# A change to a kernel

A Trainium2 kernel in raw Bass for eight cores. Each change is traced through the code before it is run; then its result is given, and at the end why.

## The inputs

From the reference program:

~~~python
kernel_name = 'mk_prb_d1_jaxref_2048_4c14d1'
~~~

The reference program's inputs, by name, type and shape, before any split over the cores:

~~~text
L0_attn_hidden_states: float32 [8, 2048, 2048]
L0_attn_in_proj_w: float32 [8192, 2048]
L0_attn_conv_w: float32 [4096, 4]
L0_attn_conv_b: float32 [4096]
L0_attn_x_proj_w: float32 [160, 4096]
L0_attn_dt_proj_w: float32 [4096, 128]
L0_attn_dt_proj_b: float32 [4096]
L0_attn_A_log: float32 [4096, 16]
L0_attn_D: float32 [4096]
L0_attn_out_proj_w: float32 [2048, 4096]
L0_ffn_W_g: float32 [8192, 2048]
L0_ffn_W_u: float32 [8192, 2048]
L0_ffn_W_d: float32 [2048, 8192]
~~~

## The kernel

This version passes the check below. Parts that the changes do not touch are left out, as marked.

~~~python
import contextlib
import numpy as np
import concourse.bass as bass
import concourse.mybir as mybir
from concourse.bass_utils import run_bass_kernel_spmd
F32 = mybir.dt.float32
BF16 = mybir.dt.bfloat16
FP8 = mybir.dt.float8e4
AF = mybir.ActivationFunctionType
ALU = mybir.AluOpType
AX = mybir.AxisListType
L = 2048
# ... lines 13 to 15 left out
H = 8192
T = 512
NC = L // T
NT = 16
KD = D // 128
KDI = DI // 128
KH = H // 128
SL = 4 * KDI
G = NC * SL
MAGIC = 12582912.0
# ... lines 26 to 36 stand in the diff
def due(ph, g):
    kind, c, s0, n, items, i0 = ph
    return max(0, min(items, ((g - s0 + 1) * items) // n))
def work(g):
    return [(ph[0], ph[1], ph[5] + i) for ph in PHASES if ph[2] <= g < ph[2] + ph[3]
            for i in range(due(ph, g - 1), due(ph, g))]
# ... lines 43 to 58 stand in the diff
    return [("dt", 0, g // 4 + 2)] if g % 4 == 3 and g // 4 + 2 < NC * KDI else []
def in_end(c):
# ... lines 61 to 67 stand in the diff
    order = list(range(6))
    queue = []
    state = {"piece": 0}
    def release(item):
        kind, c, i = item
# ... lines 73 to 79 stand in the diff
            return "dlt", i + 1
        if kind == "z":
            return "ze", 4 * i + c + 1
        return "xe", c * KDI + i + 1
    def add(item, allowed):
# ... lines 85 to 90 stand in the diff
            if b in used:
                need[used[b][0]] = max(need.get(used[b][0], 0), used[b][1])
            used[b] = release(item)
# ... lines 94 to 101 stand in the diff
    for i in range(2):
        add(("dt", 0, i), range(6))
    for g in range(G):
        now = projecting(g)
        if now and now[0] not in xpw:
# ... lines 107 to 116 stand in the diff
    return QUEUE.index(item) == QUEUE.index(last) + k
_CACHE = {}
def build_program():
    nc = bass.Bass("TRN2", target_bir_lowering=False)
    def dram_in(name, shape):
        return nc.dram_tensor(name, shape, F32, kind="ExternalInput").ap()
    def dram(name, shape, dt):
        return nc.dram_tensor(name, shape, dt, kind="Internal").ap()
    xrow = dram_in("xrow", [NT, 128, D])
    xcol = dram_in("xcol", [KD, 128, L])
    win = dram_in("win", [64, 128, 2048])
    wx = dram_in("wx", [KDI, 128, 160])
    wdt = dram_in("wdt", [KDI, 128, 128])
    wo = dram_in("wo", [16, 2, 128, 2048])
    wgu = dram_in("wgu", [KH, 128, 4096])
# ... lines 132 to 137 left out
    outT = nc.dram_tensor("outT", [128, KD, L], F32, kind="ExternalOutput").ap()
    xnsp = dram("xnsp", [NC, 128, KD * T], BF16)
    qsp = dram("qsp", [NC, 128, KD * T], BF16)
    xsp = dram("xsp", [NC * KDI, 128, T], BF16)
    zsp = dram("zsp", [NC * KDI, 128, T], BF16)
    bcsp = dram("bcsp", [NC, 32, T], BF16)
    ygsp = dram("ygsp", [NC, 128, KDI * T], BF16)
# ... lines 145 to 159 stand in the diff
        s_ygl = [S[f"ygl{i}"] for i in range(4)]
        s_bt = [S[f"bt{i}"] for i in range(4)]
        s_ct = [S[f"ct{i}"] for i in range(4)]
        s_yg = [S[f"yg{i}"] for i in range(2)]
# ... lines 164 to 170 stand in the diff
            return ctx.enter_context(nc.sbuf_tensor(name, shape, dt))
        a_sb = sb("a_sb", [128, KDI, DS], F32)
        convw_sb = sb("convw_sb", [128, KDI, 4], F32)
        convb_sb = sb("convb_sb", [128, KDI], F32)
# ... lines 175 to 181 stand in the diff
        bt = sb("bt", [128, DS, T], BF16)
        ctab = sb("ctab", [128, DS, T], BF16)
# ... lines 184 to 195 stand in the diff
        xcl = sb("xcl", [128, 3, T], BF16)
        zl = sb("zl", [128, 2, T], BF16)
        delta = sb("delta", [128, 2, T], BF16)
        sptmp = sb("sptmp", [128, T], F32)
        dxb = sb("dxb", [128, T], BF16)
        ygt = sb("ygt", [128, 2, T], BF16)
        tmp = sb("tmp", [128, 4, T], F32)
        pb = [ctx.enter_context(nc.psum_tensor(f"pb{i}", [128, 512], F32)) for i in range(8)]
        block = ctx.enter_context(nc.Block())
        ring8 = ring[:].rearrange("p a b -> p (a b)").bitcast(FP8).rearrange("p (a b) -> p a b", a=4)
# ... lines 206 to 208 left out
        pf = pch[:].rearrange("p a b -> p (a b)")
        zs = tmp[:].rearrange("p a b -> p (a b)").bitcast(BF16).rearrange("p (a b) -> p a b", b=T)
# ... lines 211 to 219 left out
        stat = lnf[:, 0:11 * NT].rearrange("p (a b) -> p a b", b=NT)
        magg = lnf[:, 176:208].rearrange("p (a b) -> p a b", b=2)
        bnb = lnf[:, 208:304].rearrange("p (a b) -> p a b", b=24)
        def bcs(c):
            return xcs[0:32, (KDI * c + 29) % 3, :]
        def st(j, k):
            return stat[:, j, 4 * k:4 * k + 4]
        def stt(j, tt):
            return stat[:, j, tt:tt + 1]
        def wait_piece(e, item):
            e.wait_ge(S["piece"], FIRST[item] + PIECES[item[0]])
        def stored(e, lanes, n):
            e.wait_ge(lanes[n % len(lanes)], 16 * (n // len(lanes) + 1))
        @block.sync
        def _(e):
            for dst, src in ((a_sb, alog), (convw_sb, convw), (convb_sb, convb), (dtb_sb, dtb), (d_sb, dvec)):
                e.dma_start(out=dst[:], in_=src).then_inc(S["const"], 16)
            def load_rows(tt):
                if tt >= 8:
                    e.wait_ge(S["tq"], tt - 7)
                    e.wait_ge(S["xn"], tt - 7)
                e.dma_start(out=xr_all[:, tt % 8, :], in_=xrow[tt]).then_inc(S[f"xr{tt % 8}"], 16)
            def load_sign(n):
                if n >= 2:
                    e.wait_ge(S["sgn"], n - 1)
                src = (wgu[n // 4][:, (n % 4) * 1024:(n % 4 + 1) * 1024] if n < 256 else
                       wd[(n - 256) // 8][:, (n % 8) * 1024:(n % 8 + 1) * 1024])
                e.dma_start(out=sgf[:, n % 2, :], in_=src).then_inc(s_sld[n % 2], 16)
            def store_sign(n):
# ... lines 249 to 255 stand in the diff
                    e.dma_start(out=xnsp[c], in_=xnbuf[:].rearrange("p a b -> p (a b)")).then_inc(S["xnst"], 16)
                e.dma_start(out=qsp[c], in_=qbuf[:].rearrange("p a b -> p (a b)")).then_inc(S["qst"], 16)
            def load_xall(c):
                e.wait_ge(S["xnst"], 16 * c)
                e.wait_ge(S["xn"], NT)
                e.wait_ge(S["tq"], NT)
                e.dma_start(out=pf[:, xall[c] * T:(xall[c] + KD) * T], in_=xnsp[c]).then_inc(S[f"xa{c}"], 16)
            def store_x(n):
                e.wait_ge(S["xs"], n + 1)
                e.dma_start(out=xsp[n], in_=xcs[:, n % 3, :]).then_inc(s_xst[n % 3], 16)
            def load_xc(i):
                if i >= 3:
                    e.wait_ge(S["y"], i - 2)
                stored(e, s_xst, i)
                e.dma_start(out=xcl[:, i % 3, :], in_=xsp[i]).then_inc(s_xl[i % 3], 16)
            def load_res(n):
                c, out, m = n // 32, (n % 32) // 16, n % 16
                if n >= 2:
                    e.wait_ge(S["evict"], n - 1)
                if m < 2 and not out:
                    e.wait_ge(S["p"], KH * (c + 1))
                if out:
                    stored(e, s_stg, n - 16)
                src = part[c, m] if out else xcol[m][:, c * T:(c + 1) * T]
                e.dma_start(out=res[n % 2], in_=src).then_inc(s_res[n % 2], 16)
            def store_stage(n):
                c, out, m = n // 32, (n % 32) // 16, n % 16
                e.wait_ge(S["evict"], n + 1)
                dst = outT[:, m, c * T:(c + 1) * T] if out else part[c, m]
                e.dma_start(out=dst, in_=stg[n % 2]).then_inc(s_stg[n % 2], 16)
            def tables_b(c, q):
                if c == 0:
                    e.wait_ge(S["qst"], 16 * NC)
# ... lines 289 to 293 left out
            def tables_c(c, q):
                if c == 0:
                    e.wait_ge(S["xnst"], 16 * (NC - 1))
# ... lines 297 to 307 left out
            load_sign(0)
            load_sign(1)
            store_ln(0)
            for j in range(KDI):
# ... lines 312 to 326 left out
                if j == KDI - 1:
                    for n in range(EARLY_SIGNS):
                        load_sign(n + 2)
                        store_sign(n)
                if j >= 1:
                    store_x(j - 1)
            store_x(KDI - 1)
# ... lines 334 to 338 left out
            for g in range(G + 4):
                c, i, q = g // SL, g // 4, g % 4
                if q == 3 and 1 <= i <= NC * KDI:
                    j = i - 1
# ... lines 343 to 359 stand in the diff
                    if i >= 2:
# ... lines 361 to 374 stand in the diff
                    for qq in range(4):
                        if g == SL * cc - 4 + qq:
                            tables_b(cc, qq)
                        if g == SL * cc - 2 + qq:
                            tables_c(cc, qq)
            load_res(112)
            load_res(113)
            for m in range(16):
                store_stage(112 + m)
# ... lines 384 to 388 left out
        def _(e):
            tmpI = sptmp[:, 0:128]
            e.iota(tmpI, [[-1, 128]], base=0, channel_multiplier=1,
                   allow_small_or_imprecise_dtypes=True).then_inc(S["iota"], 1)
            def load_wdt(i):
                if i >= 4:
# ... lines 395 to 406 stand in the diff
                dst = ring8[:, n % 4, :] if f8 else ring[:, n % 4, :]
                e.dma_start(out=dst, in_=src).then_inc(s_w[n % 4], 16)
            def load_act(kind, c):
                if kind == "xn":
                    wait_piece(e, ("gu", c - 2, KH - 1))
                    e.wait_ge(S["xnst"], 16 * c)
                    src = xnsp[c]
                else:
                    wait_piece(e, ("z", 3, 31) if c == 0 else ("in", c + 1, KDI - 1) if c < 3 else ("gu", 2, KH - 1))
                    e.wait_ge(S["qst"], 16 * (c + 1))
# ... lines 417 to 450 stand in the diff
                load_item(("x0", 0, j))
            for g in range(G):
                if g % 4 == 0 and g // 4 + 4 < NC * KDI:
                    load_wdt(g // 4 + 4)
                for item in work(g):
                    load_item(item)
                    if item[0] == "z":
                        continue
                    if follows(item, ("z", 3, 31), 4):
                        load_act("q", 0)
                    for c in range(2):
                        if follows(item, ("gu", c, KH - 1), 2):
                            load_act("xn", c + 2)
                        if follows(item, ("in", c + 2, KDI - 1), 3):
                            load_act("q", c + 1)
# ... lines 466 to 476 stand in the diff
            state = {"act": 0}
            def wait_banks(item):
                for name, value in FREED[item]:
                    e.wait_ge(S[name], value)
            def wait_w(n):
                e.wait_ge(s_w[n % 4], 16 * (n // 4 + 1))
            def transposes(tt):
                for h in range(4):
                    n = 4 * tt + h
                    if h == 0:
                        e.wait_ge(S["xn"], tt + 1)
                    if h == 2:
                        e.wait_ge(S["rq"], tt + 1)
                    if n >= 2:
                        e.wait_ge(S["te"], n - 1)
                    src = xntok if h < 2 else xqtok
                    bank = pb[6 + n % 2][:].bitcast(BF16)
                    for k in range(8):
                        m = e.transpose(bank[:, k * 128:(k + 1) * 128],
                                        src[:, ((h % 2) * 8 + k) * 128:((h % 2) * 8 + k + 1) * 128], identb[:])
                    m.then_inc(S["tr"], 1)
            def project_in(item, cols):
                n = FIRST[item]
                wait_banks(item)
                wait_w(n)
                bank = pb[BANKS[item][0]][:]
                for k in range(KD):
                    m = e.matmul(bank, ring[:, n % 4, k * 128:(k + 1) * 128], cols[:, k, :],
                                 start=(k == 0), stop=(k == KD - 1))
                m.then_inc(S["zm" if item[0] == "z" and item[1] < 3 else "piece"], 1)
            def columns(c):
                return pch[:, xall[c]:xall[c] + KD, :]
            def x_proj(n):
                j = n % KDI
                if j == 0 and n > 0:
# ... lines 512 to 520 stand in the diff
                item = ("dt", 0, i)
                if i % KDI == 0:
                    e.wait_ge(S["xpe"], c + 1)
                wait_banks(item)
                e.wait_ge(s_wdt[i % 4], 16 * (i // 4 + 1))
                e.matmul(pb[BANKS[item][0]][:], wdtr[:, i % 4, :], dtlo[:, c % 2, :],
                         start=True, stop=True).then_inc(S["dtp"], 1)
            def states_sum(g):
                i, q = g // 4, g % 4
                if i == 0:
                    e.wait_ge(S["te"], 4 * NT)
# ... lines 532 to 534 left out
                for s in range(4):
                    m = e.matmul(pb[6 + i % 2][:], identb[:], xb[:, g % 3, s, :],
                                 start=(q + s == 0), stop=(q == 3 and s == 3))
# ... lines 538 to 549 stand in the diff
                        e.wait_ge(S["act"], state["act"])
                    project_in(item, act if c > 1 else columns(1))
                elif kind == "gu":
# ... lines 553 to 557 left out
                    for a in range(2):
                        bank = pb[BANKS[item][a]][:]
                        for k in range(KD):
                            o = (a * KD + k) * 128
                            m = e.matmul(bank, ring8[:, n % 4, o:o + 128], act[:, k, :],
                                         start=(k == 0), stop=(k == KD - 1))
                    m.then_inc(S["piece"], 1)
                elif kind == "dn":
# ... lines 566 to 589 stand in the diff
            e.wait_ge(S["te"], 16)
            for j in range(KDI):
                project_in(("x0", 0, j), act)
# ... lines 593 to 600 left out
            for g in range(G):
# ... lines 602 to 605 left out
                for item in work(g):
                    item_work(item)
                for n in x_items(g - 3):
# ... lines 609 to 621 stand in the diff
            e.tensor_scalar(a_flat, a_flat, -1.0, None, ALU.mult).then_inc(S["negA"], 1)
            cw = convw_sb[:].rearrange("p a b -> p (a b)")
            e.tensor_scalar(cw, cw, 0.5, None, ALU.mult)
            e.tensor_scalar(convb_sb[:], convb_sb[:], 0.5, None, ALU.mult).then_inc(S["half"], 1)
            def tile_stats(tt):
# ... lines 627 to 630 left out
                m.then_inc(S["bn"], 1)
                e.reduce_max(stat[:, 0, tt:tt + 1], xr, AX.X)
                e.wait_ge(S["bn"], tt + 1)
                e.bn_aggr(magg[:, tt, :], bnb[:, tt % 4, :])
                e.tensor_reduce(stat[:, 1, tt:tt + 1], xr, AX.X, ALU.min).then_inc(S["stat"], 1)
            def chain(k):
                mean, var = magg[:, 4 * k:4 * k + 4, 0], magg[:, 4 * k:4 * k + 4, 1]
                ch = S["chain"]
                n = 13 * k
                e.wait_ge(S["lnr"], 4 * k + 2)
# ... lines 641 to 648 left out
                e.wait_ge(S["lnr"], 4 * k + 4)
# ... lines 650 to 661 left out
            def quantize(tt):
                t = tln[tt % 2]
                e.wait_ge(S["tq"], tt + 1)
                e.tensor_scalar(t, t, MAGIC, MAGIC + 127.0, ALU.add, ALU.min).then_inc(S["q1"], 1)
                e.wait_ge(S["q1"], tt + 1)
                if tt > 0:
                    e.wait_ge(S["tr"], 4 * tt)
                e.tensor_scalar(xqtok, t, MAGIC - 128.0, MAGIC, ALU.max, ALU.subtract).then_inc(S["q2"], 1)
            def conv(n):
                j = n % KDI
                e.wait_ge(S["xe"], n + 1)
                for tap in range(3):
                    if tap > 0:
                        e.wait_ge(S["conv"], 3 * n + tap)
                    e.scalar_tensor_tensor(cacc[:, n % 2, :], xpre[:, n % 2, tap:tap + T],
                                           convw_sb[:, j, tap:tap + 1], cacc[:, n % 2, :],
                                           ALU.mult, ALU.add).then_inc(S["conv"], 1)
            def delta_sum(i):
                e.wait_ge(S["sp"], 3 * i + 3)
                e.tensor_tensor(delta[:, i % 2, :], delta[:, i % 2, :], sptmp[:], ALU.add).then_inc(S["da"], 1)
# ... lines 682 to 694 left out
            def scan(g):
                c, j, q = g // SL, (g // 4) % KDI, g % 4
                e.wait_ge(S["dbx"], g + 1)
                for s in range(4):
# ... lines 699 to 703 left out
                    m = e.tensor_tensor_scan(xb[:, g % 3, s, :] if c == NC - 1 else d, d, xb[:, g % 3, s, :],
                                             h0, ALU.mult, ALU.add)
                m.then_inc(S["scan"], 1)
            def h_c(g):
# ... lines 708 to 711 left out
                if c < NC - 1:
# ... lines 713 to 716 left out
            def gate(i):
                y = ygt[:, i % 2, :]
                e.wait_ge(S["ns"], 4 * i + 4)
                if i >= 2:
                    stored(e, s_yg, i - 2)
                e.scalar_tensor_tensor(y, xcl[:, i % 3, :], d_sb[:, i % KDI:i % KDI + 1], pb[6 + i % 2][:],
                                       ALU.mult, ALU.add).then_inc(S["y"], 1)
                e.wait_ge(S["y"], i + 1)
                stored(e, s_zl, i)
                e.tensor_tensor(y, y, zl[:, i % 2, :], ALU.mult).then_inc(S["gate"], 1)
            def x_mul(n):
                c = n // KDI
                e.wait_ge(S["xt"], n - KDI * X_TANH[0] + 1)
                e.wait_ge(S["xp"], n - 2)
                stored(e, s_xst, n - 3)
                if n % KDI < 3:
                    e.wait_ge(S["bcst"], 16 * c)
                e.scalar_tensor_tensor(xcs[:, n % 3, :], xpre[:, n % 2, 0:T], 1.0, cacc[:, n % 2, :],
                                       ALU.add, ALU.mult).then_inc(S["xs"], 1)
            def p_mul(u):
                c = u // KH
                item = ("gu", c, u % KH)
                t = tmp[:, u % 3, :]
                e.wait_ge(S["silu"], u + 1)
                if c in GU_TANH:
                    e.scalar_tensor_tensor(t, t, 1.0, pb[BANKS[item][0]][:], ALU.add, ALU.mult).then_inc(S["pt"], 1)
                    e.wait_ge(S["pt"], u + 1)
                if u == 0:
                    wait_piece(e, ("z", 3, 31))
                if u == 48:
                    wait_piece(e, ("in", 1, KDI - 1))
# ... lines 748 to 754 stand in the diff
                    stored(e, s_stg, n - 2)
                if c in GU_TANH and not out:
                    e.scalar_tensor_tensor(stg[n % 2], pb[BANKS[item][0]][:], 0.5, res[n % 2],
                                           ALU.mult, ALU.add).then_inc(S["evict"], 1)
                else:
                    e.tensor_tensor(stg[n % 2], pb[BANKS[item][0]][:], res[n % 2], ALU.add).then_inc(S["evict"], 1)
            for tt in range(4):
                tile_stats(tt)
            chain(0)
# ... lines 764 to 766 left out
            chain(1)
            for j in range(KDI):
# ... lines 769 to 775 left out
                if j in (9, 17):
                    chain(2 if j == 9 else 3)
# ... lines 778 to 780 left out
            e.wait_ge(S["te"], 4 * NT)
            dbx(0)
            for g in range(G + 3):
                q = g % 4
                if g < G:
                    scan(g)
                if 1 <= g <= G:
                    h_c(g - 1)
                if q == 2 and g >= 6:
                    gate((g - 6) // 4)
                if q == 1 and g // 4 + 1 < NC * KDI:
                    delta_sum(g // 4 + 1)
                if q == 3 and g // 4 + 1 < NC * KDI:
                    dx(g // 4 + 1)
# ... lines 795 to 810 stand in the diff
                add_residual(112 + m)
        @block.scalar
# ... lines 813 to 821 stand in the diff
                e.wait_ge(S["stat"], 4 * k + 4)
                e.activation(st(6, k), var, AF.Ln, bias=eps5).then_inc(ln, 1)
                e.wait_ge(ln, 4 * k + 1)
                e.activation(st(2, k), st(6, k), AF.Exp, scale=-0.5).then_inc(ln, 1)
                e.wait_ge(S["chain"], 13 * k + 2)
# ... lines 827 to 829 left out
            def scale_rows(tt):
                e.wait_ge(S["chain"], 13 * (tt // 4) + 13)
                if tt >= 2:
                    e.wait_ge(S["q2"], tt - 1)
                e.activation(tln[tt % 2], xr_all[:, tt % 8, :], AF.Identity, scale=stt(4, tt),
                             bias=stt(8, tt)).then_inc(S["tq"], 1)
            def norm_rows(tt):
                if tt > 0:
                    e.wait_ge(S["tr"], 4 * (tt - 1) + 2)
                e.activation(xntok, xr_all[:, tt % 8, :], AF.Identity, scale=stt(2, tt),
                             bias=stt(7, tt)).then_inc(S["xn"], 1)
            def rescale(tt):
                e.wait_ge(S["q2"], tt + 1)
                e.activation(xqtok, xqtok, AF.Copy, scale=stt(5, tt)).then_inc(S["rq"], 1)
            def evict_transposed(tt):
                c, o = tt // 4, (tt % 4) * 128
                for h in range(4):
                    n = 4 * tt + h
                    e.wait_ge(S["tr"], n + 1)
                    if tt % 4 == 0 and h == 0 and c > 1:
                        e.wait_ge(S["xnst"], 16 * (c - 1))
                    if tt % 4 == 0 and h == 2 and c > 0:
                        e.wait_ge(S["qst"], 16 * c)
                    dst = qbuf if h >= 2 else (act if c == 0 else xnbuf)
                    e.activation(dst[:, (h % 2) * 8:(h % 2 + 1) * 8, o:o + 128],
                                 pb[6 + n % 2][:].bitcast(BF16).rearrange("p (a b) -> p a b", b=128),
                                 AF.Copy).then_inc(S["te"], 1)
            def evict_x(n, bank):
                c, j = n // KDI, n % KDI
                if n >= 2:
# ... lines 860 to 868 stand in the diff
                c = n // KDI
                e.wait_ge(S["conv"], 3 * n + 3)
                if c in X_TANH:
                    e.activation(xpre[:, n % 2, 0:T], cacc[:, n % 2, :], AF.Tanh).then_inc(S["xt"], 1)
                else:
                    if n >= 3:
                        e.wait_ge(S["xp"], n - 2)
                        stored(e, s_xst, n - 3)
                    if c > 0 and n % KDI < 3:
                        e.wait_ge(S["bcst"], 16 * c)
                    e.activation(xcs[:, n % 3, :], cacc[:, n % 2, :], AF.Silu, scale=2.0).then_inc(S["xs"], 1)
            def silu_z(j, c):
# ... lines 881 to 884 left out
                if j >= 2:
                    e.wait_ge(s_zst[c], 16 * (j - 1))
                e.activation(zs[:, (j % 2) * 4 + c, :], pb[BANKS[("z", c, j)][0]][:], AF.Silu).then_inc(S["ze"], 1)
            def evict_proj(c):
                if c > 0:
                    e.wait_ge(S["bcst"], 16 * c)
                e.wait_ge(S["xp"], KDI * (c + 1))
                if c >= 2:
                    e.wait_ge(S["dtp"], KDI * (c - 1))
                e.activation(dtlo[:, c % 2, :], pb[4][:], AF.Copy)
                stored(e, s_xst, KDI * c + 29)
                e.activation(bcs(c), pb[5][0:32, :], AF.Copy).then_inc(S["xpe"], 1)
            def softplus(i):
# ... lines 898 to 903 left out
                v = pb[BANKS[("dt", 0, i)][0]][:]
# ... lines 905 to 911 left out
            def exps(g, s):
# ... lines 913 to 915 left out
                if g >= 2 and s == 0:
                    if (g - 2) // SL < NC - 1:
# ... lines 918 to 924 left out
            def convert(g):
                j, q = (g // 4) % KDI, g % 4
                e.wait_ge(S["scan"], g + 1)
                e.activation(xb[:, g % 3, :, :], dA[:, g % 2, :, :], AF.Copy).then_inc(S["cvt"], 1)
                e.activation(hcar[:, j, 4 * q:4 * q + 4], dA[:, g % 2, :, T - 1], AF.Copy).then_inc(S["hcar"], 1)
            def silu_g(u):
# ... lines 931 to 933 left out
                if u % KH < 3:
                    if c == 0:
                        for cc in range(NC):
                            e.wait_ge(s_zst[cc], 16 * KDI)
                    else:
                        e.wait_ge(S["evict"], 32 * c)
# ... lines 940 to 943 left out
                if c in GU_TANH:
                    e.activation(tmp[:, u % 3, :], pb[BANKS[item][0]][:], AF.Tanh, scale=0.5).then_inc(S["silu"], 1)
                else:
                    e.activation(tmp[:, u % 3, :], pb[BANKS[item][0]][:], AF.Silu).then_inc(S["silu"], 1)
            e.wait_ge(S["const"], 80)
            e.activation(a_flat, a_flat, AF.Exp).then_inc(S["aexp"], 1)
            e.wait_ge(S["half"], 1)
            chain(0)
# ... lines 952 to 960 left out
            chain(1)
            for j in range(KDI):
                if j >= 2:
                    silu_x(j - 2)
                item = ("x0", 0, j)
                wait_piece(e, item)
                evict_x(j, pb[BANKS[item][0]][:])
                if j in (9, 17):
                    chain(2 if j == 9 else 3)
# ... lines 970 to 978 left out
            for n in range(EARLY_SIGNS):
                sign(n)
# ... lines 981 to 984 left out
            e.wait_ge(S["negA"], 1)
            for s in range(4):
                exps(0, s)
# ... lines 988 to 993 stand in the diff
                    xi = ("in", n // KDI, n % KDI)
                    wait_piece(e, xi)
                    evict_x(n, pb[BANKS[xi][0]][:])
                for s in range(4):
                    if s == 2:
                        for n in x_items(g - 2):
                            if n // KDI in X_TANH:
# ... lines 1001 to 1008 stand in the diff
                for n in signs[2:]:
                    sign(n)
                for u in gu_units(g - 1):
                    if u // KH in GU_TANH:
                        silu_g(u)
                for n in x_items(g - 2):
                    if n // KDI not in X_TANH:
                        silu_x(n)
                for j in z_items(g - 1):
                    for cc in range(NC):
                        silu_z(j, cc)
                for u in gu_units(g - 1):
                    if u // KH not in GU_TANH:
                        silu_g(u)
                for cc in range(1, NC):
                    if g == in_end(cc) + 4:
                        evict_proj(cc)
    return nc
def kernel(L0_attn_hidden_states, L0_attn_in_proj_w, L0_attn_conv_w,
# ... lines 1028 to 1041 left out
    win = tiles(L0_attn_in_proj_w, 64, 16).reshape(64, 128, 2048)
    wx = np.ascontiguousarray(f(L0_attn_x_proj_w).T.reshape(KDI, 128, 160))
    wdt = np.ascontiguousarray(f(L0_attn_dt_proj_w).reshape(KDI, 128, 128).transpose(0, 2, 1))
    wo = np.ascontiguousarray(
# ... lines 1046 to 1053 left out
    shared = dict(win=win, wx=wx, wdt=wdt, wo=wo, wgu=wgu, wd=wd,
# ... lines 1055 to 1069 left out
~~~

## The check

Each version is built for the chip and then run in the instruction-level simulator with its race detector on. The run must end, and the outputs must be finite and agree with the reference within bounds. A version can fail by a data race, a semaphore race, a deadlock, NaN or inf, wrong values, a read of memory that it has not written, or a refusal by the build. The simulator fills memory that was never written with NaN and refuses most reads of bytes that still belong to an earlier tile.

## Change 1, to the kernel above

~~~diff
--- before.py
+++ after.py
@@ -26,11 +26,11 @@
 N_PIECE = 384
 EARLY_SIGNS = 4
 PHASES = (
-    ("z", 0, 0, 62, 32, 0),
-    ("in", 1, 62, 36, 32, 0), ("gu", 0, 66, 32, 24, 0), ("gu", 0, 98, 34, 40, 24),
-    ("dn", 0, 132, 34, 16, 0), ("in", 2, 136, 38, 32, 0), ("out", 0, 170, 16, 16, 0), ("gu", 1, 187, 62, 64, 0),
-    ("dn", 1, 249, 36, 16, 0), ("in", 3, 254, 46, 32, 0), ("out", 1, 287, 19, 16, 0), ("gu", 2, 307, 62, 64, 0),
-    ("dn", 2, 369, 29, 16, 0), ("out", 2, 399, 16, 16, 0), ("gu", 3, 416, 62, 64, 0), ("dn", 3, 478, 30, 16, 0),
+    ("z", 0, 0, 60, 64, 0),
+    ("in", 1, 60, 40, 32, 0), ("gu", 0, 63, 37, 22, 0), ("gu", 0, 100, 40, 42, 22),
+    ("dn", 0, 141, 37, 32, 0), ("in", 2, 143, 39, 32, 0), ("out", 0, 179, 16, 32, 0), ("gu", 1, 197, 61, 64, 0),
+    ("dn", 1, 258, 35, 32, 0), ("in", 3, 262, 46, 32, 0), ("out", 1, 294, 19, 32, 0), ("gu", 2, 314, 60, 64, 0),
+    ("dn", 2, 374, 29, 32, 0), ("out", 2, 403, 15, 32, 0), ("gu", 3, 420, 60, 64, 0), ("dn", 3, 480, 31, 32, 0),
 )
 GU_TANH = (0,)
 X_TANH = (1, 2)
@@ -43,16 +43,16 @@
 def x_items(g):
     return [c * KDI + i for kind, c, i in work(g) if kind == "in"]
 def z_items(g):
-    return [i for kind, c, i in work(g) if kind == "z"]
+    return [i // 2 for kind, c, i in work(g) if kind == "z" and i % 2 == 1]
 def gu_units(g):
     return [c * KH + i for kind, c, i in work(g) if kind == "gu"]
 def evictions(g):
-    return [32 * c + (16 if kind == "out" else 0) + i for kind, c, i in work(g)
-            if kind in ("dn", "out")]
+    return [32 * c + (16 if kind == "out" else 0) + i // 2 for kind, c, i in work(g)
+            if kind in ("dn", "out") and i % 2 == 1]
 def signs_due(g):
     if g < 0:
         return EARLY_SIGNS
-    return min(N_PIECE, EARLY_SIGNS + 2 * (g + 1) + max(0, g + 1 - 98))
+    return min(N_PIECE, EARLY_SIGNS + 2 * (g + 1) + max(0, g + 1 - 100))
 def sign_pieces(g):
     return range(signs_due(g - 1), signs_due(g))
 def dt_items(g):
@@ -61,7 +61,9 @@
     return [ph[2] + ph[3] for ph in PHASES if ph[0] == "in" and ph[1] == c][0]
 def projecting(g):
     return [ph[1] for ph in PHASES if ph[0] == "in" and ph[2] <= g <= ph[2] + ph[3] + 5]
-PIECES = {"x0": 1, "z": 1, "in": 1, "gu": 1, "dn": 2, "out": 2, "dt": 0}
+def z_chunks(i):
+    return (0, 1) if i % 2 == 0 else (2, 3)
+PIECES = {"x0": 1, "z": 1, "in": 1, "gu": 1, "dn": 1, "out": 1, "dt": 0}
 def tables():
     first, banks, waits, xpw = {}, {}, {}, {}
     used = {}
@@ -73,7 +75,7 @@
         if kind == "gu":
             return "p", c * KH + i + 1
         if kind in ("dn", "out"):
-            return "evict", 32 * c + (16 if kind == "out" else 0) + i + 1
+            return "evict", 32 * c + (16 if kind == "out" else 0) + i // 2 + 1
         if kind == "x0":
             return "xe", i + 1
         if kind == "dt":
@@ -85,6 +87,11 @@
         kind, c, i = item
         first[item] = state["piece"]
         state["piece"] += (c == 3) if kind == "z" else PIECES[kind]
+        if kind not in ("dt", "x0") and (kind != "z" or c == 3):
+            queue.append(item)
+        if kind in ("dn", "out") and i % 2 == 1:
+            banks[item], waits[item] = banks[(kind, c, i - 1)], []
+            return
         mine = [b for b in order if b in allowed][:2 if kind == "gu" else 1]
         need = {}
         for b in mine:
@@ -94,8 +101,6 @@
             order.remove(b)
             order.append(b)
         banks[item], waits[item] = mine, sorted(need.items())
-        if kind not in ("dt", "x0") and (kind != "z" or c == 3):
-            queue.append(item)
     for j in range(KDI):
         add(("x0", 0, j), range(4))
     used[4] = used[5] = ("xpe", 1)
@@ -107,10 +112,13 @@
             xpw[now[0]] = sorted({used[4], used[5]})
             used[4] = used[5] = ("xpe", now[0] + 1)
         for item in dt_items(g) + work(g):
-            for c in range(4) if item[0] == "z" else (item[1],):
-                add((item[0], c, item[2]), range(4) if now else range(6))
-    for m in range(16):
-        add(("out", 3, m), range(6))
+            if item[0] == "z":
+                for c in z_chunks(item[2]):
+                    add(("z", c, item[2] // 2), range(4) if now else range(6))
+            else:
+                add(item, range(4) if now else range(6))
+    for i in range(32):
+        add(("out", 3, i), range(6))
     return first, banks, waits, xpw, queue
 FIRST, BANKS, FREED, XP_FREED, QUEUE = tables()
 def follows(item, last, k):
@@ -145,15 +153,15 @@
     guf8 = dram("guf8", [KH, 128, 4096], FP8)
     dnf8 = dram("dnf8", [16, 128, 8192], FP8)
     part = dram("part", [NC, 16, 128, T], F32)
-    names = ("const p0 aexp iota negA xr0 xr1 xr2 xr3 xr4 xr5 xr6 xr7 bn stat lnr chain tq q1 q2 rq xn tr te xnst qst wx0 wx1 wx2 wx3 wx4 wx5 "
+    names = ("const p0 aexp iota negA xr0 xr1 xr2 xr3 xr4 xr5 xr6 xr7 bn stat lnr chain tq q1 q2 rq xn tr te xnst qst wx0 wx1 wx2 wx3 "
              "wdt0 wdt1 wdt2 wdt3 w0 w1 w2 w3 piece xe ze xpre conv xs xst0 xst1 xst2 zst0 zst1 zst2 zst3 zm xa1 xa2 xa3 half xt "
              "xp xpe bcst bt0 bt1 bt2 bt3 ct0 ct1 ct2 ct3 dtp dlt sp da dx dbx exp scan cvt hcar hc ns "
-             "y gate yg0 yg1 xl0 xl1 xl2 zl0 zl1 sld0 sld1 sgn sst0 sst1 act ygl0 ygl1 ygl2 ygl3 silu p evict "
-             "pt res0 res1 stg0 stg1 prod halo zero").split()
+             "y gate yg0 yg1 xl0 xl1 xl2 zl0 zl1 sld0 sld1 sgn sst0 sst1 sst2 act ygl0 ygl1 ygl2 ygl3 silu p evict "
+             "pt hr res0 res1 stg0 stg1 prod halo zero").split()
     with contextlib.ExitStack() as ctx:
         S = {n: ctx.enter_context(nc.semaphore("s_" + n)) for n in names}
         s_w = [S[f"w{i}"] for i in range(4)]
-        s_wx = [S[f"wx{i}"] for i in range(6)]
+        s_wx = [S[f"wx{i}"] for i in range(4)]
         s_wdt = [S[f"wdt{i}"] for i in range(4)]
         s_xst = [S[f"xst{i}"] for i in range(3)]
         s_zst = [S[f"zst{i}"] for i in range(4)]
@@ -164,7 +172,7 @@
         s_xl = [S[f"xl{i}"] for i in range(3)]
         s_zl = [S[f"zl{i}"] for i in range(2)]
         s_sld = [S[f"sld{i}"] for i in range(2)]
-        s_sst = [S[f"sst{i}"] for i in range(2)]
+        s_sst = [S[f"sst{i}"] for i in range(3)]
         s_res = [S[f"res{i}"] for i in range(2)]
         s_stg = [S[f"stg{i}"] for i in range(2)]
         def sb(name, shape, dt):
@@ -175,7 +183,7 @@
         dtb_sb = sb("dtb_sb", [128, KDI], F32)
         d_sb = sb("d_sb", [128, KDI], F32)
         hcar = sb("hcar", [128, KDI, DS], F32)
-        halo = sb("halo", [128, 2, KDI, 3], F32)
+        halo = sb("halo", [128, KDI, 3], F32)
         identb = sb("identb", [128, 128], BF16)
         cst = sb("cst", [128, 2], F32)
         dtlo = sb("dtlo", [128, 2, T], BF16)
@@ -184,12 +192,12 @@
         act = sb("act", [128, KD, T], BF16)
         pch = sb("pch", [128, KH, T], BF16)
         ring = sb("ring", [128, 4, 2048], BF16)
-        wxr = sb("wxr", [128, 6, 160], BF16)
+        wxr = sb("wxr", [128, 4, 160], BF16)
         wdtr = sb("wdtr", [128, 4, 128], BF16)
         dA = sb("dA", [128, 2, 4, T], F32)
         xb = sb("xb", [128, 3, 4, T], BF16)
         sgf = sb("sgf", [128, 2, 1024], F32)
-        sg8 = sb("sg8", [128, 2, 1024], FP8)
+        sg8 = sb("sg8", [128, 3, 1024], FP8)
         xpre = sb("xpre", [128, 2, 516], F32)
         cacc = sb("cacc", [128, 2, T], F32)
         xcs = sb("xcs", [128, 3, T], BF16)
@@ -249,7 +257,7 @@
                 e.wait_ge(S["sgn"], n + 1)
                 dst = (guf8[n // 4][:, (n % 4) * 1024:(n % 4 + 1) * 1024] if n < 256 else
                        dnf8[(n - 256) // 8][:, (n % 8) * 1024:(n % 8 + 1) * 1024])
-                e.dma_start(out=dst, in_=sg8[:, n % 2, :]).then_inc(s_sst[n % 2], 16)
+                e.dma_start(out=dst, in_=sg8[:, n % 3, :]).then_inc(s_sst[n % 3], 16)
             def store_ln(c):
                 e.wait_ge(S["te"], 4 * (4 * c + 4))
                 if c > 0:
@@ -343,17 +351,6 @@
                     e.wait_ge(S["gate"], j + 1)
                     e.dma_start(out=ygsp[j // KDI][:, (j % KDI) * T:(j % KDI + 1) * T],
                                 in_=ygt[:, j % 2, :]).then_inc(s_yg[j % 2], 16)
-                if g < G:
-                    for n in sign_pieces(g):
-                        if n + 2 < N_PIECE:
-                            load_sign(n + 2)
-                        store_sign(n)
-                for n in x_items(g - 2):
-                    store_x(n)
-                for j in z_items(g - 1):
-                    for cc in range(NC):
-                        e.wait_ge(S["ze"], 4 * j + cc + 1)
-                        e.dma_start(out=zsp[cc * KDI + j], in_=zs[:, (j % 2) * 4 + cc, :]).then_inc(s_zst[cc], 16)
                 if q == 3 and i + 2 < NC * KDI:
                     load_xc(i + 2)
                 if q == 2 and i < NC * KDI:
@@ -361,14 +358,25 @@
                         e.wait_ge(S["gate"], i - 1)
                     e.wait_ge(s_zst[i // KDI], 16 * (i % KDI + 1))
                     e.dma_start(out=zl[:, i % 2, :], in_=zsp[i]).then_inc(s_zl[i % 2], 16)
-                for n in evictions(g - 2):
-                    store_stage(n)
                 for n in evictions(g - 1):
                     if n % 32 < 2:
                         load_res(n)
                 for n in evictions(g):
                     if n % 32 >= 2:
                         load_res(n)
+                if g < G:
+                    for n in sign_pieces(g):
+                        if n + 2 < N_PIECE:
+                            load_sign(n + 2)
+                        store_sign(n)
+                for n in x_items(g - 3):
+                    store_x(n)
+                for j in z_items(g - 1):
+                    for cc in range(NC):
+                        e.wait_ge(S["ze"], 4 * j + cc + 1)
+                        e.dma_start(out=zsp[cc * KDI + j], in_=zs[:, (j % 2) * 4 + cc, :]).then_inc(s_zst[cc], 16)
+                for n in evictions(g - 2):
+                    store_stage(n)
                 for cc in range(1, NC):
                     if g == in_end(cc) + 6:
                         store_bc(cc)
@@ -395,12 +403,15 @@
                     e.wait_ge(S["dtp"], i - 3)
                 e.dma_start(out=wdtr[:, i % 4, :], in_=wdt[i % KDI]).then_inc(s_wdt[i % 4], 16)
             def load_wx(n):
-                if n >= 6:
-                    e.wait_ge(S["xp"], n - 5)
-                e.dma_start(out=wxr[:, n % 6, :], in_=wx[n % KDI]).then_inc(s_wx[n % 6], 16)
-            def load_wx_behind(n):
-                for k in ([n - 2] if n % KDI >= 2 else []) + ([n - 1, n] if n % KDI == KDI - 1 else []):
-                    load_wx(k)
+                if n >= 4:
+                    e.wait_ge(S["xp"], n - 3)
+                e.dma_start(out=wxr[:, n % 4, :], in_=wx[n % KDI]).then_inc(s_wx[n % 4], 16)
+            count = {"x": 0, "wx": 0}
+            def load_wx_behind(is_x):
+                count["x"] += is_x
+                if count["wx"] < count["x"] and (count["x"] - count["wx"] > 3 or (count["x"] % KDI == 0 and not is_x)):
+                    load_wx(count["wx"])
+                    count["wx"] += 1
             def load_w(n, src, f8=False):
                 if n >= 4:
                     e.wait_ge(S["piece"], n - 3)
@@ -417,34 +428,34 @@
                     src = qsp[c]
                 e.dma_start(out=actf, in_=src).then_inc(S["act"], 16)
             def load_yg(c):
-                wait_piece(e, ("dn", c, 15))
+                wait_piece(e, ("dn", c, 31))
                 for s in range(2):
                     e.wait_ge(s_yg[s], 16 * 16 * (c + 1))
                 for h in range(4):
                     e.dma_start(out=pf[:, h * 4096:(h + 1) * 4096],
                                 in_=ygsp[c][:, h * 4096:(h + 1) * 4096]).then_inc(s_ygl[h], 16)
+            def signs_stored(n):
+                for k in range(n - 2, n + 1):
+                    stored(e, s_sst, k)
             def load_item(item):
                 kind, c, i = item
-                n = FIRST[item]
+                n = FIRST[item] if kind != "z" else 0
                 if kind in ("x0", "in"):
                     load_w(n, win[i])
-                    load_wx_behind(c * KDI + i)
-                elif kind == "z":
-                    load_w(n, win[KDI + i])
+                elif kind == "z" and i % 2 == 0:
+                    n = FIRST[("z", 0, i // 2)]
+                    load_w(n, win[KDI + i // 2])
                 elif kind == "gu":
                     if c == 0:
-                        e.wait_ge(s_sst[0], 16 * (2 * i + 2))
-                        e.wait_ge(s_sst[1], 16 * (2 * i + 2))
+                        signs_stored(4 * i + 3)
                     load_w(n, guf8[i], True)
                 elif kind == "dn":
                     if c == 0:
-                        e.wait_ge(s_sst[0], 16 * (128 + 4 * i + 4))
-                        e.wait_ge(s_sst[1], 16 * (128 + 4 * i + 4))
-                    load_w(n, dnf8[i][:, 0:4096], True)
-                    load_w(n + 1, dnf8[i][:, 4096:8192], True)
-                else:
-                    load_w(n, wo[i, 0])
-                    load_w(n + 1, wo[i, 1])
+                        signs_stored(256 + 4 * i + 3)
+                    load_w(n, dnf8[i // 2][:, (i % 2) * 4096:(i % 2 + 1) * 4096], True)
+                elif kind == "out":
+                    load_w(n, wo[i // 2, i % 2])
+                load_wx_behind(kind in ("x0", "in"))
             for i in range(4):
                 load_wdt(i)
             for j in range(KDI):
@@ -466,11 +477,11 @@
                     if follows(item, ("gu", 2, KH - 1), 2):
                         load_act("q", 3)
                     for c in range(3):
-                        if follows(item, ("dn", c, 15), 2):
+                        if follows(item, ("dn", c, 31), 3):
                             load_yg(c)
-            for m in range(16):
-                load_item(("out", 3, m))
-                if m == 1:
+            for i in range(32):
+                load_item(("out", 3, i))
+                if i == 3:
                     load_yg(3)
         @block.tensor
         def _(e):
@@ -512,9 +523,9 @@
                     for name, value in XP_FREED[n // KDI]:
                         e.wait_ge(S[name], value)
                 e.wait_ge(S["xs"], n + 1)
-                e.wait_ge(s_wx[n % 6], 16 * (n // 6 + 1))
-                e.matmul(pb[4][:], wxr[:, n % 6, 0:128], xcs[:, n % 3, :], start=(j == 0), stop=(j == KDI - 1))
-                e.matmul(pb[5][0:32, :], wxr[:, n % 6, 128:160], xcs[:, n % 3, :],
+                e.wait_ge(s_wx[n % 4], 16 * (n // 4 + 1))
+                e.matmul(pb[4][:], wxr[:, n % 4, 0:128], xcs[:, n % 3, :], start=(j == 0), stop=(j == KDI - 1))
+                e.matmul(pb[5][0:32, :], wxr[:, n % 4, 128:160], xcs[:, n % 3, :],
                          start=(j == 0), stop=(j == KDI - 1)).then_inc(S["xp"], 1)
             def dt_proj(i):
                 c = i // KDI
@@ -538,12 +549,12 @@
                 m.then_inc(S["ns"], 1)
             def item_work(item):
                 kind, c, i = item
-                n = FIRST[item]
+                n = FIRST[item] if kind != "z" else 0
                 if kind == "z":
-                    for cc in range(NC):
-                        if i == 0 and cc > 0:
+                    for cc in z_chunks(i):
+                        if i < 2 and cc > 0:
                             e.wait_ge(S[f"xa{cc}"], 16)
-                        project_in(("z", cc, i), columns(cc) if cc > 0 else act)
+                        project_in(("z", cc, i // 2), columns(cc) if cc > 0 else act)
                 elif kind == "in":
                     if i == 0 and c > 1:
                         state["act"] += 16
@@ -566,24 +577,22 @@
                     if i == 0:
                         e.wait_ge(S["p"], KH * (c + 1))
                     wait_banks(item)
-                    bank = pb[BANKS[item][0]][:]
-                    for h in range(2):
-                        wait_w(n + h)
-                        for k in range(32):
-                            m = e.matmul(bank, ring8[:, (n + h) % 4, k * 128:(k + 1) * 128], pch[:, 32 * h + k, :],
-                                         start=(h + k == 0), stop=(h == 1 and k == 31))
-                        m.then_inc(S["piece"], 1)
+                    wait_w(n)
+                    bank, h = pb[BANKS[item][0]][:], i % 2
+                    for k in range(32):
+                        m = e.matmul(bank, ring8[:, n % 4, k * 128:(k + 1) * 128], pch[:, 32 * h + k, :],
+                                     start=(h + k == 0), stop=(h == 1 and k == 31))
+                    m.then_inc(S["piece"], 1)
                 else:
                     wait_banks(item)
-                    bank = pb[BANKS[item][0]][:]
-                    for h in range(2):
-                        wait_w(n + h)
-                        for k in range(16):
-                            if i == 0 and k % 8 == 0:
-                                e.wait_ge(s_ygl[2 * h + k // 8], 16 * (c + 1))
-                            m = e.matmul(bank, ring[:, (n + h) % 4, k * 128:(k + 1) * 128], pch[:, 16 * h + k, :],
-                                         start=(h + k == 0), stop=(h == 1 and k == 15))
-                        m.then_inc(S["piece"], 1)
+                    wait_w(n)
+                    bank, h = pb[BANKS[item][0]][:], i % 2
+                    for k in range(16):
+                        if i < 2 and k % 8 == 0:
+                            e.wait_ge(s_ygl[2 * h + k // 8], 16 * (c + 1))
+                        m = e.matmul(bank, ring[:, n % 4, k * 128:(k + 1) * 128], pch[:, 16 * h + k, :],
+                                     start=(h + k == 0), stop=(h == 1 and k == 15))
+                    m.then_inc(S["piece"], 1)
             e.wait_ge(S["p0"], 1)
             for tt in range(4):
                 transposes(tt)
@@ -609,13 +618,13 @@
                     x_proj(n)
             states_sum(G - 2)
             states_sum(G - 1)
-            for m in range(16):
-                item_work(("out", 3, m))
+            for i in range(32):
+                item_work(("out", 3, i))
         @block.vector
         def _(e):
             e.memset(cst[:, 0:1], 1e-5)
             e.memset(cst[:, 1:2], 1e-8)
-            e.memset(halo[:].rearrange("p a b c -> p (a b c)"), 0.0).then_inc(S["zero"], 1)
+            e.memset(halo[:].rearrange("p a b -> p (a b)"), 0.0).then_inc(S["zero"], 1)
             e.wait_ge(S["iota"], 1)
             e.tensor_single_scalar(identb[:], sptmp[:, 0:128], 0.0, ALU.is_equal).then_inc(S["p0"], 1)
             e.wait_ge(S["aexp"], 1)
@@ -748,7 +757,7 @@
                 e.tensor_tensor(pch[:, u % KH, :], t, pb[BANKS[item][1]][:], ALU.mult).then_inc(S["p"], 1)
             def add_residual(n):
                 c, out, m = n // 32, (n % 32) // 16, n % 16
-                item = ("out" if out else "dn", c, m)
+                item = ("out" if out else "dn", c, 2 * m + 1)
                 wait_piece(e, item)
                 e.wait_ge(s_res[n % 2], 16 * (n // 2 + 1))
                 if n >= 2:
@@ -795,16 +804,12 @@
                 for n in x_items(g - 2):
                     if n // KDI in X_TANH:
                         x_mul(n)
-                for u in gu_units(g - 1):
-                    if u // KH in GU_TANH:
-                        p_mul(u)
                 if g + 1 < G:
                     dbx(g + 1)
                 for n in x_items(g - 1):
                     conv(n)
                 for u in gu_units(g - 1):
-                    if u // KH not in GU_TANH:
-                        p_mul(u)
+                    p_mul(u)
                 for n in evictions(g - 1):
                     add_residual(n)
             for m in range(16):
@@ -813,9 +818,9 @@
         def _(e):
             def sign(n):
                 e.wait_ge(s_sld[n % 2], 16 * (n // 2 + 1))
-                if n >= 2:
-                    stored(e, s_sst, n - 2)
-                e.activation(sg8[:, n % 2, :], sgf[:, n % 2, :], AF.Sign, saturate=False).then_inc(S["sgn"], 1)
+                if n >= 3:
+                    stored(e, s_sst, n - 3)
+                e.activation(sg8[:, n % 3, :], sgf[:, n % 2, :], AF.Sign, saturate=False).then_inc(S["sgn"], 1)
             def chain(k):
                 mean, var = magg[:, 4 * k:4 * k + 4, 0], magg[:, 4 * k:4 * k + 4, 1]
                 ln = S["lnr"]
@@ -860,9 +865,10 @@
                     e.wait_ge(S["conv"], 3 * (n - 1))
                     e.wait_ge(S["xs"], n - 1)
                 e.wait_ge(S["halo"], n - KDI + 1) if c > 0 else e.wait_ge(S["zero"], 1)
-                e.activation(xpre[:, n % 2, 0:3], halo[:, c % 2, j, :], AF.Copy)
+                e.activation(xpre[:, n % 2, 0:3], halo[:, j, :], AF.Copy).then_inc(S["hr"], 1)
                 e.activation(xpre[:, n % 2, 3:3 + T], bank, AF.Copy)
-                e.activation(halo[:, (c + 1) % 2, j, :], bank[:, T - 3:T], AF.Copy).then_inc(S["halo"], 1)
+                e.wait_ge(S["hr"], n + 1)
+                e.activation(halo[:, j, :], bank[:, T - 3:T], AF.Copy).then_inc(S["halo"], 1)
                 e.activation(cacc[:, n % 2, :], bank, AF.Identity, scale=convw_sb[:, j, 3:4],
                              bias=convb_sb[:, j:j + 1]).then_inc(S["xe"], 1)
             def silu_x(n):
@@ -988,6 +994,8 @@
             for g in range(G):
                 c, i, q = g // SL, g // 4, g % 4
                 signs = list(sign_pieces(g))
+                for n in signs[:1]:
+                    sign(n)
                 if g >= 1 and (g - 1) // SL < NC - 1:
                     convert(g - 1)
                 for n in x_items(g - 1):
@@ -1001,8 +1009,8 @@
                                 silu_x(n)
                     if g + 1 < G:
                         exps(g + 1, s)
-                    if s % 2 == 1:
-                        for n in signs[s // 2:s // 2 + 1]:
+                    if s == 1:
+                        for n in signs[1:2]:
                             sign(n)
                 if q == 0 and i + 1 < NC * KDI:
                     softplus(i + 1)
~~~

### Trace

1. The diff, hunk by hunk.
 - PHASES: z, dn and out counted in half items (64, 32, 32), with new start steps.
 - z_items, evictions, signs_due: halves mapped back to whole items by odd i; the sign knee moves from 98 to 100.
 - z_chunks and PIECES: one piece per half.
 - tables(): queue append moved; an odd dn/out half inherits its partner's bank; z is added by chunk pair; 32 final out halves.
 - Semaphores: wx4, wx5 dropped; sst2, hr added; lane lists resized.
 - SBUF: halo loses its double buffer; wxr 6 to 4 slots; sg8 2 to 3 slots.
 - store_sign: slot and lane n % 3.
 - Sync loop: sign, x and z stores moved behind load_xc, the zl load and the res loads; store_x lags g - 3; store_stage is last of the moved stores.
 - gpsimd: load_wx over four slots, load_wx_behind by counters, load_yg at half 31, signs_stored, load_item by halves.
 - PE: x_proj slots n % 4, z chunk pairs, dn and out by halves.
 - DVE: halo memset, add_residual item 2m+1, p_mul order.
 - ACT: sign with three slots, evict_x with hr, first sign moved ahead of convert.

2. Phase arithmetic. `due` for z: g=0 gives 64//60 = 1, g=1 gives 128//60 = 2, g=59 gives 64. Thus item 0 runs at g=0 and item 1 at g=1, so z_items(1) = [0]; z_items(0) is empty. For dn 0, halves (2m, 2m+1) form tile m, and evictions lists m at the odd half. Order and totals are consistent.

3. Banks of halves. Does the odd half risk its bank being reassigned? In tables() the odd half returns without taking a bank, and `used[b] = release(item)` of the even half names evict 32c + 16·out + m + 1, which follows the second half because add_residual waits for item 2m+1's piece. A later user of that bank waits for that evict. The odd half's waits are [], which is right, since it continues the same group: start at h + k == 0 and stop at h == 1. Other items between the halves use other banks. Closed.

4. Sign slots. sign(n) for n >= 3 waits `stored(e, s_sst, n - 3)`, the last store from the same sg8 slot; store n waits sgn >= n + 1. For gu item 0, signs_stored(3) waits stores 1, 2, 3; store 3 on lane 0 implies store 0 there. The per-lane counts hold. sgf keeps two slots, released by sgn >= n - 1. Closed.

5. halo single-buffered. The copy into xpre reads halo[j] and increments hr; the rewrite of halo[j] waits hr >= n + 1. The next chunk's read waits halo >= n - KDI + 1. One increment per x item on a single engine, so the counts agree. Closed.

6. wxr with four slots. load_wx(n) waits xp >= n - 3, the end of x_proj(n - 4), which releases the slot. When is each load issued? For the x0 items on gpsimd, load_wx_behind(True) raises x first. At x=1, 2, 3 nothing is loaded. At x=4, 4 - 0 > 3 loads wx 0. At x=5, 5 - 1 = 4 loads wx 1. Each later x0 item loads one. At x=KDI the difference is 4, and wx KDI-4 is loaded; the second alternative, `count["x"] % KDI == 0 and not is_x`, is false because is_x holds. With KDI = 32 (the 32 z columns of the old phase), wx 0 to 28 are issued in the prologue and 29, 30, 31 are not. The old code issued `[n - 1, n]` as well at n % KDI == KDI - 1, so all 32 were issued there.

7. Who issues 29 to 31? Only load_item of a non-x item, that is, work(0), work(1) and so on in the g loop. The line after `load_item(("x0", 0, j))` is `for g in range(G):`, whose first statement at g=0 is `load_wdt(g // 4 + 4)` = load_wdt(4). Its i >= 4 branch waits dtp >= 1. Could dtp reach 1 by then? dtp rises only in dt_proj, and dt_proj(0) first does `e.wait_ge(S["xpe"], c + 1)` = 1. xpe rises only in evict_proj, and evict_proj(0) waits `xp >= KDI * (c + 1)` = 32. xp reaches 32 only after x_proj(31), and x_proj(29) waits s_wx[29 % 4 = 1] >= 16 * (29 // 4 + 1) = 128. Lane 1 carries wx 1, 5, ..., 25 = seven loads = 112. The eighth is wx 29, behind gpsimd's own load_wdt(4).

8. That closes a cycle: gpsimd at load_wdt(4) needs dtp; dtp needs xpe; xpe needs xp = 32; x_proj(29) needs wx 29; wx 29 stands later in gpsimd's program. The left-out prologue lines of the PE and ACT call x_proj and evict_proj for chunk 0, but the waits inside those functions are printed, so their placement cannot break the cycle.

9. The moved sync blocks. At g=2, q=2, i=0, the zl load waits `s_zst[0]` >= 16. z tile 0 (all of items 0 and 1) is stored by z_items(g - 1) = z_items(1) = [0], also at g=2. Formerly that store stood above the zl load; now it stands below it. The lane's only printed increment is that store, on the same in-order sync stream, so sync would wait for its own later instruction. This is a second self-block, independent of step 7. For i=1 (g=6), tile 1 completes with item 3 at g=3 and is stored at g=4, so only the first trip is affected.

10. The other sync moves. load_res for m >= 2 waits evict >= n - 1 from the previous tile pair, while store_stage now comes after it. add_residual(n) waits stg of n - 2, whose store was issued in an earlier step at this pace of roughly one tile a step. No earlier fault appears; a closer check would not matter behind a prologue stall.

11. New operands: ACT copies between SBUF and PSUM, fp8 sg8 in SBUF, and matmul slices are of the same kinds as before, and SBUF shrinks on balance (halo 384 floats and wxr 320 bf16 elements saved, sg8 up 1 KiB). No build refusal is visible, and no race stands ahead of the stall: x_proj, the sign stores and the halo are all guarded.

12. Ranking. The cycle of step 7 is met at the start of the main loop on every schedule, and step 9 would stop sync at g=2 by itself. The forecast is that the run stalls with gpsimd waiting on dtp and PE waiting on wx 29, a deadlock.

Verdict before the run: it deadlocks (chance of passing: 2 in 100).

### Result

The version deadlocked.

~~~text
DeadlockException: Deadlock detected!
simulate(): machine quiescent with 5 timeline(s) still parked — deadlock:
  Core 0: PE waits for PL, PL waits for PE.
  Core 0: PE is stuck at I-7323 (EventSemaphore, just before kernel.py:527): s_wx1 (Sem127) is 112 and must be >= 128. PL I-3969 (DMACopy, kernel.py:408) would add 16, but comes 5 instructions after I-3964, where PL is stuck; 24 more instructions would add to it.
  Core 0: PL is stuck at I-3964 (EventSemaphore, just before kernel.py:404): s_dtp (Sem168) is 0 and must be >= 1. PE I-7337 (Matmult, kernel.py:537) would add 1, but comes 14 instructions after I-7323, where PE is stuck; 127 more instructions would add to it.
  Core 0: ACT is stuck at I-42352 (EventSemaphore, just before kernel.py:900): s_xp (Sem157) is 29 and must be >= 32. PE I-7325 (Matmult, kernel.py:528) would add 1, but comes 2 instructions after I-7323, where PE is stuck; 98 more instructions would add to it.
  Core 0: SP is stuck at I-188 (EventSemaphore, just before kernel.py:311): s_xpe (Sem158) is 0 and must be >= 1. ACT I-42355 (Activation, kernel.py:902) would add 1, but comes 3 instructions after I-42352, where ACT is stuck; 3 more instructions would add to it.
  Core 0: DVE is stuck at I-30680 (EventSemaphore, just before kernel.py:690): s_sp (Sem170) is 0 and must be >= 3. ACT I-42357 (Activation, kernel.py:911) would add 1, but comes 5 instructions after I-42352, where ACT is stuck; 383 more instructions would add to it.
~~~

## Trying a fix

Steps 6 to 8 found it: s_wx1 is 112 against 128 because wx 29 stands behind load_wdt(4), where PL sees s_dtp 0. Issue wx 29 to 31 before the loop. Step 9's zl self-block on sync needs its load below the z stores.

~~~diff
--- before.py
+++ after.py
@@ -354,9 +354,4 @@
                 if q == 3 and i + 2 < NC * KDI:
                     load_xc(i + 2)
-                if q == 2 and i < NC * KDI:
-                    if i >= 2:
-                        e.wait_ge(S["gate"], i - 1)
-                    e.wait_ge(s_zst[i // KDI], 16 * (i % KDI + 1))
-                    e.dma_start(out=zl[:, i % 2, :], in_=zsp[i]).then_inc(s_zl[i % 2], 16)
                 for n in evictions(g - 1):
                     if n % 32 < 2:
@@ -376,4 +371,9 @@
                         e.wait_ge(S["ze"], 4 * j + cc + 1)
                         e.dma_start(out=zsp[cc * KDI + j], in_=zs[:, (j % 2) * 4 + cc, :]).then_inc(s_zst[cc], 16)
+                if q == 2 and i < NC * KDI:
+                    if i >= 2:
+                        e.wait_ge(S["gate"], i - 1)
+                    e.wait_ge(s_zst[i // KDI], 16 * (i % KDI + 1))
+                    e.dma_start(out=zl[:, i % 2, :], in_=zsp[i]).then_inc(s_zl[i % 2], 16)
                 for n in evictions(g - 2):
                     store_stage(n)
@@ -461,4 +461,6 @@
             for j in range(KDI):
                 load_item(("x0", 0, j))
+            for j in range(3):
+                load_wx_behind(False)
             for g in range(G):
                 if g % 4 == 0 and g // 4 + 4 < NC * KDI:
~~~

The three added loads wait for xp of 26, 27 and 28, and the stalled run had reached 29, so gpsimd gets through. The zl load now follows its store at g=2 and still precedes gate(i), four steps later. No buffer or semaphore is added. The risk is a fault in the main loop, which no run has reached yet; the printed bank, sign and stage waits look consistent, while left-out lines remain unchecked. Chance of passing: 80 in 100.

The patched version deadlocked.

~~~text
DeadlockException: Deadlock detected!
simulate(): machine quiescent with 5 timeline(s) still parked — deadlock:
  Core 0: DVE waits for ACT, ACT waits for PE, PE waits for DVE.
  Core 0: DVE is stuck at I-34288 (EventSemaphore, just before kernel.py:745): s_xt (Sem156) is 48 and must be >= 49. ACT I-46586 (Activation, kernel.py:880) would add 1, but comes 14 instructions after I-46572, where ACT is stuck; 15 more instructions would add to it.
  Core 0: ACT is stuck at I-46572 (EventSemaphore, just after kernel.py:937): s_piece (Sem138) is 197 and must be >= 198. PE I-14588 (Matmult, kernel.py:517) would add 1, but comes 17 instructions after I-14571, where PE is stuck; 474 more instructions would add to it.
[cut]
~~~

### A second try, on top of the first

The first cycle is gone; the run now meets a fault it hid. ACT needs piece 198, which is in 2 item 17; DVE needs xt 49, for x_mul(80). The message is cut before PE's line. By `due`, dn 0 half 18 and in 15 come at step 162, dt 42 and in 16 at 163, dn 0 half 19 and in 17 at 164. The first four take four banks, so in 17 gets half 18's bank and waits evict 10. That add_residual(9) stands at DVE step 165 behind x_mul(80); its tanh stands in ACT step 165 behind evict_x(81), which needs in 17. The early `return` in tables() sets this off: an odd half never renews its bank in `order`. It must move that bank to the end, for dn and out alike.

~~~diff
--- before.py
+++ after.py
@@ -92,4 +92,5 @@
         if kind in ("dn", "out") and i % 2 == 1:
             banks[item], waits[item] = banks[(kind, c, i - 1)], []
+            order.append(order.pop(order.index(banks[item][0])))
             return
         mine = [b for b in order if b in allowed][:2 if kind == "gu" else 1]
~~~

At step 164 the in item 17 now takes the bank of in 15, freed by ACT at step 163. With four banks and at most three allocations between two halves, no open tile's bank is handed out, and a closed one is reused a step later at the earliest. Later bank assignments all shift, so a wait elsewhere could become circular, and the left-out PE loop order is unchecked; the printed order speaks against it. Chance of passing: 80 in 100.

The patched version passed the check.

The run confirms that both cycles are gone and that the zl order holds; the last kernel was not run on a chip. It cures the faults. Pool now waits for xp 26 to 28 before the first z weights, and the zl load gives up its place ahead of the sign, x and z stores. By the code, moving the z stores above it would also end the self-block; that was not run. No run tested the zl hunk alone.

## Why change 1 failed

Two orders had to agree, and both rules come from the code.

The first is the Pool queue: an engine stuck at a wait cannot issue a later load. The earlier `load_wx_behind` protected it, because it also issued `[n - 1, n]` at `n % KDI == KDI - 1`, ahead of the g loop. The zl load on sync falls under the same rule; the earlier kernel placed it after the z stores.

The second is bank choice. `order` picks the bank longest without an allocation, and it relies on a bank's place also telling roughly when its last matmul ends. The earlier kernel ran both halves of a tile in one item, so it did. Split halves keep a bank open over later allocations, so its place no longer tells that. The item behind the odd half could then get a bank whose evict had yet to run; the patch has the odd half renew the place.

A chip would hang too: the Trainium skill's page on debugging hangs lists unsatisfiable semaphore waits as a cause.

The trace in hindsight. The forecast of a deadlock at the start of the main loop was right, decided by steps 6 to 8.

Step 1's "one piece per half" holds for dn and out only: a z item counts a piece only with chunk 3, so only the odd half adds one.

Step 3 missed the second fault. The wait for evict keeps a later user of the bank safe from a race, but "Closed" was false: when that user is an in item placed before the evict can run, the wait is part of a cycle. "Other items between the halves use other banks" was asserted uncounted. It holds for the items between the halves, but the item right behind the odd half took the tile's bank.

Step 10's "roughly one tile a step" is false for the dn phases: 16 tiles in 37 steps for dn 0. Its "a closer check would not matter behind a prologue stall" left the main loop unread, where the second deadlock stood.

Step 11's "halo 384 floats" should be 96 floats a partition (192 to 96), which is 384 bytes. "SBUF shrinks on balance" is also false: 384 + 640 bytes saved equal the 1024 that `sg8` adds.

Step 9's self-block is right by the code but was never shown by a run: SP parked earlier, on xpe. The patched version has the zl load after the store at g=2.

To carry over. When a change postpones loads on an in-order queue, list what that queue waits for between the old and new place, and check whether any such wait needs the postponed loads. When it splits an item that holds a bank, count the allocations from the first part to just past the last, and check that whoever takes the bank next can wait for its release.
